# A change to a kernel

A Trainium2 kernel in raw Bass. Each change is traced through the code before it is run; then its result is given, and at the end why.

## The inputs

From the reference program:

~~~python
kernel_name = 'mk_adaln_d2_jaxref_r8_d1f6f8'
~~~

The reference program's inputs, by name, type and shape:

~~~text
L0_attn_x: float32 [16, 512, 128]
L0_attn_in_proj_w: float32 [128, 512]
L0_attn_conv_w: float32 [4, 1, 256]
L0_attn_conv_b: float32 [256]
L0_attn_x_proj_w: float32 [256, 48]
L0_attn_dt_proj_w: float32 [16, 256]
L0_attn_dt_proj_b: float32 [256]
L0_attn_A_log: float32 [256, 16]
L0_attn_D: float32 [256]
L0_attn_out_proj_w: float32 [256, 128]
L0_ffn_gate_w: float32 [8, 128]
L0_ffn_w1: float32 [8, 128, 512]
L0_ffn_b1: float32 [8, 512]
L0_ffn_w2: float32 [8, 512, 128]
L0_ffn_b2: float32 [8, 128]
L0_c: float32 [16, 128]
L0_wmod: float32 [128, 768]
L1_attn_Wq: float32 [128, 16, 64]
L1_attn_Wk: float32 [128, 16, 64]
L1_attn_Wv: float32 [128, 16, 64]
L1_attn_Wo: float32 [16, 64, 128]
L1_attn_proj: float32 [64, 64]
L1_attn_W1: float32 [128, 512]
L1_attn_b1: float32 [512]
L1_attn_W2: float32 [512, 128]
L1_attn_b2: float32 [128]
L1_attn_ln1_g: float32 [128]
L1_attn_ln1_b: float32 [128]
L1_attn_ln2_g: float32 [128]
L1_attn_ln2_b: float32 [128]
L1_ffn_gate_w: float32 [16, 128]
L1_ffn_w1: float32 [16, 64, 128]
L1_ffn_w2: float32 [16, 128, 64]
L1_ffn_sfc1: float32 [256, 128]
L1_ffn_sfc2: float32 [256, 128]
L1_ffn_sfc3: float32 [128, 256]
L1_c: float32 [16, 128]
L1_wmod: float32 [128, 768]
~~~

## The kernel

This version passes the check below. Parts that the changes do not touch are left out, as marked.

~~~python
from contextlib import ExitStack
import concourse.bass as bass
from concourse import mybir
F32 = mybir.dt.float32
F32R = mybir.dt.float32r
BF16 = mybir.dt.bfloat16
U32 = mybir.dt.uint32
ALU = mybir.AluOpType
ACT = mybir.ActivationFunctionType
AX = mybir.AxisListType
RMAX = bass.bass_isa.ReduceOp.max
P = 128
NB, T, D = 16, 512, 128
J = T // P
# ... lines 15 to 41 left out
KEEP, KEEP_N = columns([("ident", P), ("iota", E1), ("wv", HD)])
ONCE, ONCE_N = columns([("wmod0", 6 * D), ("wmod1", 6 * D), ("c0", NB), ("c1", NB),
# ... lines 44 to 54 left out
        self.sem, self.per = sem, per
    def __call__(self, batch, n):
        return self.sem, batch * self.per + n
class Chain:
    def __init__(self, eng, signal):
        self.eng, self.step_of, self.n, self.batch = eng, signal, 0, None
# ... lines 61 to 63 left out
    def step(self, ins):
        self.n += 1
        ins.then_inc(self.step_of.sem, 1)
        self.eng.wait_ge(*self.step_of(self.batch, self.n))
# ... lines 68 to 77 left out
def hold(eng, passed):
    eng.sem_inc(passed, 1)
def norm_dve(dve, ln, src, it, passed):
    norm_stats(dve, ln, src, it, passed)
    norm_apply(dve, ln, src, it)
def norm_stats(dve, ln, src, it, passed):
# ... lines 84 to 88 left out
    hold(dve, passed)
# ... lines 90 to 92 left out
def norm_apply(dve, ln, src, it):
    dve.wait_ge(*ln.rstd(it, 1))
    for j in range(J):
        last = dve.tensor_scalar(ln.xh[:, j, :], src[:, j, :], ln.mv[:, j, 0:1], ln.rs[:, j:j + 1],
                                 ALU.subtract, ALU.mult)
    last.then_inc(ln.xhat.sem, 1)
def norm_pool(pool, ln, half, it, passed):
    pool.wait_ge(*ln.stats(it, 1))
    hold(pool, passed)
# ... lines 102 to 104 left out
def norm_pe(pe, ln, ps, ident, it):
    pe.wait_ge(*ln.xhat(it, 1))
    for j in range(J):
        last = pe.transpose(ps[:, j * P:(j + 1) * P], ln.xh[:, j, :], ident)
# ... lines 109 to 113 left out
def mid(ap, n):
    return ap.unsqueeze(1).to_broadcast([ap.shape[0], n, ap.shape[1]])
def inner(ap, m):
    return ap.unsqueeze(2).to_broadcast([ap.shape[0], ap.shape[1], m])
def adaln_depth2(nc, x, keep, once, one, up1, two, pick16, pickd, out):
    ctx = ExitStack()
    with ctx:
        held = []
        def sem(name):
            held.append(nc.alloc_semaphore(name=name))
# ... lines 124 to 136 left out
        gate_rows = nc.dram_tensor("gate_rows", (4, NB, D), F32, kind="Internal").ap()
        pq_dram = nc.dram_tensor("pq_dram", (P, HD), F32, kind="Internal").ap()
        x2_dram = nc.dram_tensor("x2_dram", (NB, P, J * D), F32, kind="Internal").ap()
        h3_dram = nc.dram_tensor("h3_dram", (NB, P, T), F32, kind="Internal").ap()
        kv_dram = nc.dram_tensor("kv_dram", (NB, P, PR * VW + 1), F32, kind="Internal").ap()
        kept = sbuf(ctx)
        keep_sb = kept("keep_sb", [P, KEEP_N])
        ident, iota, wv = (keep_sb[:, KEEP[n][0]:KEEP[n][0] + KEEP[n][1]] for n in ("ident", "iota", "wv"))
        modc = kept("modc", [P, 2, NB, 4])
# ... lines 146 to 154 left out
        with ExitStack() as part:
# ... lines 156 to 161 left out
            sc = sb("sc", [P, 2 * NB])
            gr_s = sb("gr_s", [NB, T])
            gr_m = sb("gr_m", [NB, T])
            gr = sb("gr", [NB, T])
# ... lines 166 to 168 left out
            with nc.Block() as block:
# ... lines 170 to 185 left out
                def _(act):
                    act.wait_ge(w_in, 32)
                    act.activation(sc[:, :], W("c0", 0, 2 * NB), ACT.Silu).then_inc(c_ready, 1)
# ... lines 189 to 193 left out
                def _(pe):
# ... lines 195 to 202 left out
                    for l in range(2):
                        for k, col in enumerate((0, 1, 3, 4)):
                            at = (l * 4 + k) * NB
                            last = pe.matmul(banks[6][:, at:at + NB], W(f"wmod{l}", col * D, (col + 1) * D),
                                             sc[:, l * NB:(l + 1) * NB], start=True, stop=True)
                    last.then_inc(mods, 1)
                    for l in range(2):
                        for k, col in enumerate((2, 5)):
                            at = (l * 2 + k) * D
                            last = pe.matmul(banks[7][0:NB, at:at + D], sc[:, l * NB:(l + 1) * NB],
# ... lines 213 to 215 left out
                def _(dve):
                    dve.wait_ge(mods, 1)
                    ps = banks[6][:, 0:2 * 4 * NB].rearrange("p (l k b) -> p l b k", l=2, k=4)
# ... lines 219 to 223 left out
                    gp = banks[7][0:NB, :]
                    dve.tensor_scalar(gr_s[:, :], gp, 0.0, 2.0, ALU.is_ge, ALU.mult).then_inc(chain_s, 1)
                    dve.tensor_scalar(gr_m[:, :], gp, -1.0, None, ALU.mult).then_inc(chain_s, 1)
# ... lines 227 to 231 left out
                    dve.scalar_tensor_tensor(gr[:, :], gr_s[:, :], -1.0, gr_m[:, :], ALU.add, ALU.mult)\
                       .then_inc(gr_ready, 1)
            end_part()
        with ExitStack() as part:
# ... lines 236 to 298 left out
            bmx = sb("bmx", [P, 1])
            cb = sb("cb", [P, 1])
            ncb = sb("ncb", [P, 1])
            Ek = sb("Ek", [P, J, HD])
            V = sb("V", [P, J, PR, VW])
            w_in, a_exp, a_neg, init, passed, w_high, w_low = (
# ... lines 305 to 309 left out
            (in_done, xraw, zsilu, conv, xc_ok, xdbl, dtr_ok, s_hi, s_mid, s_rem, s_remb, s_lo, dtps, dtabs, dtexp,
             dtln, dtmax, dt_ok, dtx_ok, acc0, bb, cbc, dec_ok, u_ok, scan, z_ok, accum, yz_ok, oproj, ao_ok,
             x1_ok, chainA) = (sig(n, p) for n, p in (
                 ("in_done", 4), ("xraw", 2), ("zsilu", 2), ("conv", 2), ("xc_ok", 1), ("xdbl", 1), ("dtr_ok", 1),
                 ("s_hi", 1), ("s_mid", 1), ("s_rem", 1), ("s_remb", 1), ("s_lo", 1), ("dtps", 2), ("dtabs", 2),
                 ("dtexp", 1), ("dtln", 1), ("dtmax", 2), ("dt_ok", 1), ("dtx_ok", 1), ("acc0", 1), ("bb", NS),
# ... lines 316 to 327 stand in the diff
            UPS = {2: (0, 1), 3: (2, 3), 4: (4, 5), 5: (6, 7), 6: (8, 9), 7: (10, 11), 8: (12, 13), 9: (14, 15)}
            DOWNS = {3: 0, 4: 1, 5: 2, 6: 3, 7: 4, 8: 5, 9: 6, 10: 7}
# ... lines 330 to 336 stand in the diff
            GATE = {4: 0, 5: 1}
            NORM1, TURN, SILU = 5, 6, 11
            XIN = {7: 0, 8: 1}
            CONV = {8: 0, 9: 1}
            uses = {n: [] for n in range(2, 7)}
# ... lines 342 to 344 left out
            for n, entry in enumerate(ring):
                uses[2 + n % 3].append(entry)
            for e in range(E0):
                uses[5 + e % 2].append((f"down{e}", prod_ok, e + 1))
            keys = [(f"{name}{m}", done, m + 1) for m in range(2 * J)
                    for name, done in (("k", sq_ok), ("d", ush), ("v", vc))]
            for n, entry in enumerate(keys):
# ... lines 352 to 357 stand in the diff
            def free1(pe, name, b):
                entries = uses[bank_of[name]]
                n = [entry[0] for entry in entries].index(name)
                if n > 0:
                    _, done, count = entries[n - 1]
                    pe.wait_ge(*done(b, count))
                elif not isinstance(b, int) or b > 0:
# ... lines 365 to 384 stand in the diff
                        if a is not None:
                            sp.wait_ge(*ao_ok(a, 0))
                            sp.dma_start(ga[:, :], gate_rows[0, a].partition_broadcast(P)).then_inc(ga_in.sem, 16)
                        if b is not None:
                            sp.wait_ge(*x2_ok(b, 0))
                            sp.dma_start(gb[:, :], gate_rows[1, b].partition_broadcast(P)).then_inc(gb_in.sem, 16)
                            sp.wait_ge(*x2_ok(b, 1))
                            sp.dma_start(x2_dram[b], x2[:, :, :].rearrange("p j d -> p (j d)"))\
                              .then_inc(x2_out.sem, 16)
                        if a is not None:
                            sp.dma_start(x1[:, :, :], x_v[a]).then_inc(r_in.sem, 16)
                        if b is not None:
                            sp.wait_ge(*L3.out(b, 1))
                            sp.dma_start(h3_dram[b], hT3[:, :]).then_inc(h3_out.sem, 16)
                    sweep(sp, step)
                    sp.wait_ge(*x2_out(NB, 0))
                    sp.wait_ge(*h3_out(NB, 0))
                    sp.wait_ge(*kv_out(NB, 0))
                staged = Ek[:, :, :].rearrange("p j n -> p (j n)")
                @block.scalar
                def _(act):
# ... lines 406 to 461 left out
                    def modulate2(b):
                        act.wait_ge(*L2.turned(b, 1))
                        act.wait_ge(*up(b, 0))
                        act.activation(hT2[:, :], bank1("turn2"), ACT.Identity, scale=modc[:, 0, b, 3:4],
# ... lines 466 to 468 left out
                    def gate_exp(b):
                        act.wait_ge(*lshift(b, 1))
                        act.activation(ex[:, :, :], lm[:, :, :], ACT.Exp).then_inc(lexp.sem, 1)
                    def keep_gates(b):
                        act.wait_ge(*gturn(b, 1))
                        act.wait_ge(*b2ps(b, 0))
                        act.activation(gT[:, :], bank1("gates")[:, 0:P], ACT.Copy).then_inc(gT_ok.sem, 1)
                    def relu(n, b):
# ... lines 477 to 479 left out
                        act.activation(hid[:, e % 2, f, :], bank1(f"up{n}"), ACT.Relu,
                                       bias=b1c[:, n:n + 1]).then_inc(hid_ok.sem, 1)
                    def modulate3(b):
                        act.wait_ge(*L3.turned(b, 1))
                        act.wait_ge(*vps(b, 0))
                        act.wait_ge(*h3_out(b, 0))
                        act.activation(hT3[:, :], bank1("turn3"), ACT.Identity, scale=modc[:, 1, b, 1:2],
                                       bias=modc[:, 1, b, 0:1]).then_inc(L3.out.sem, 1)
                    def key_tile(m, b):
                        j, s = divmod(m, 2)
                        act.wait_ge(*kps(b, m + 1))
                        act.wait_ge(*ssum(b, m - 1 if m >= 2 else 0))
                        if m < 2:
                            act.wait_ge(*kv_out(b, 0))
                        act.activation(sq[:, m % 2, :], bank1(f"k{m}"), ACT.Square).then_inc(sq_ok.sem, 1)
                        act.wait_ge(*vps(b, m + 1))
                        act.wait_ge(*kv(b, 0))
                        act.activation(V[:, j, 4 * s:4 * s + 4, 0:P],
                                       bank1(f"v{m}").rearrange("p (r d) -> p r d", r=4),
                                       ACT.Copy).then_inc(vc.sem, 1)
                    def key_exp(j, b):
                        act.wait_ge(*ncb_ok(b, 1))
                        act.wait_ge(*ush(b, 2 * J))
                        act.activation(Ek[:, j, :], Ek[:, j, :], ACT.Exp, bias=ncb[:, 0:1]).then_inc(kf.sem, 1)
                    def keep_sums(b):
                        act.wait_ge(*kv(b, 1))
                        act.wait_ge(*ssum(b, 2 * J))
                        act.wait_ge(*kv_out(b, 0))
                        for n, (first, count) in enumerate(((0, 3), (3, 3), (6, 2))):
                            act.activation(kvs[:, first * VW:(first + count) * VW],
                                           banks[5 + n][:, 0:count * VW], ACT.Copy).then_inc(kvs_ok.sem, 1)
# ... lines 511 to 518 stand in the diff
                                for q in UPS.get(slot, ()):
                                    relu(2 * q, b)
                                    relu(2 * q + 1, b)
                                if slot == GATES:
                                    keep_gates(b)
                                for m in KEYS.get(slot, ())[:1]:
                                    key_tile(m, b)
                            if a is not None and slot + 1 <= NS - 1:
                                decay(slot + 1, a)
                            if b is not None and slot == NORM2:
                                modulate2(b)
                            if b is not None and slot == NORM3:
                                modulate3(b)
                            if n is not None and slot == NS:
                                split_x(n)
                            if b is not None:
                                for m in KEYS.get(slot, ())[1:]:
                                    key_tile(m, b)
                            if a is not None and slot in GATE:
                                silu_z(GATE[slot], a)
                            if n is not None:
                                if slot == TURN:
                                    modulate1(n)
                                if slot in XIN:
                                    keep_x(XIN[slot], n)
                                if slot == SILU:
                                    silu_x(n)
                        if n is not None:
                            round_rest(n)
                            magnitude(0, n)
                            magnitude(1, n)
                            softplus(n)
                        if b is not None:
                            for j in range(J):
                                key_exp(j, b)
# ... lines 554 to 560 stand in the diff
                def _(pool):
                    pool.memset(xpad[:, :, 0:PAD], 0.0).then_inc(init, 1)
                    pool.memset(V[:, :, :, P:VW], 1.0).then_inc(init, 1)
# ... lines 564 to 578 left out
                    def second_residual(b):
                        pool.wait_ge(*fadd(b, E0))
                        pool.wait_ge(*gb_in(b, 16))
                        pool.tensor_tensor(facc[:, :, :], facc[:, :, :], mid(gb[:, :], J), ALU.mult)\
                            .then_inc(x2m.sem, 1)
                        pool.wait_ge(*x2m(b, 1))
                        pool.wait_ge(*x2_out(b, 0))
# ... lines 586 to 606 stand in the diff
                                    add_expert(PRODS[slot], b)
                                if slot == max(PRODS):
                                    second_residual(b)
                                if slot == NORM3:
                                    norm_pool(pool, L3, half, b, passed)
                            if n is not None and slot == NORM1:
                                norm_pool(pool, L1, half, n, passed)
                            if a is not None and slot > 0:
                                add_state(slot - 1, a)
                        if a is not None:
                            norm_pool(pool, L2, half, a, passed)
                        if b is not None:
                            largest_key(b)
                    sweep(pool, step)
                @block.tensor
                def _(pe):
                    pe.wait_ge(w_in, 48)
                    pe.wait_ge(w_low, E0)
                    def turn1(a, n):
                        if a is not None:
                            pe.wait_ge(*zsilu(a, G))
                        norm_pe(pe, L1, banks[7], ident, n)
# ... lines 629 to 649 left out
                    def spread(k, which, a):
# ... lines 651 to 657 left out
                        pe.matmul(banks[which][:, :], pick_sb[:, at:at + 1].to_broadcast([96, P]), S[0:96, :],
                                  start=True, stop=True).then_inc((cbc if which else bb).sem, 1)
                    def out_proj(a):
                        free1(pe, "oproj", a)
                        pe.wait_ge(*yz_ok(a, 1))
                        for j in range(J):
                            for g in range(G):
                                last = pe.matmul(bank1("oproj")[:, j * D:(j + 1) * D], yz[:, g, j * P:(j + 1) * P],
                                                 outw[:, g, :], start=(g == 0), stop=(g == G - 1))
                        last.then_inc(oproj.sem, 1)
                    def turn2(a):
                        free1(pe, "turn2", a)
                        norm_pe(pe, L2, banks[bank_of["turn2"]], ident, a)
                    def gate_logits(a, b):
                        pe.wait_ge(*kvs_ok(b, 0))
# ... lines 673 to 679 left out
                    def turn_gates(b):
                        pe.wait_ge(*gw(b, 1))
                        free1(pe, "gates", b)
                        pe.transpose(bank1("gates")[:, 0:P], gp[:, :, :].rearrange("p j e -> p (j e)"),
                                     ident).then_inc(gturn.sem, 1)
# ... lines 685 to 688 left out
                    def ups(q, b):
                        for n in range(2 * q, 2 * q + 2):
                            e, f = divmod(n, FC)
                            free1(pe, f"up{n}", b)
                            first = e * FF + f * P
                            split_product(pe, bank1(f"up{n}"), (w1_high[:, first:first + P],
                                                                w1_low[:, first:first + P]),
                                          (hT2h[:, :], hT2l[:, :])).then_inc(up.sem, 1)
                    def downs(e, b):
                        pe.wait_ge(*hid_ok(b, FC * (e + 1)))
                        free1(pe, f"down{e}", b)
                        for j in range(J):
                            for f in range(FC):
                                last = pe.matmul(bank1(f"down{e}")[:, j * D:(j + 1) * D],
# ... lines 703 to 705 left out
                    def turn3(b):
                        free1(pe, "turn3", b)
                        norm_pe(pe, L3, banks[bank_of["turn3"]], ident, b)
                    def key_tile(m, b):
                        j, s = divmod(m, 2)
                        if m == 0:
                            pe.wait_ge(*L3.out(b, 1))
                        for name, w, done in (("k", wk, kps), ("d", pk[:, :], dps), ("v", wv, vps)):
# ... lines 714 to 719 stand in the diff
                            free1(pe, "kv1", b)
                            pe.wait_ge(*facc0(b, 1))
                            if a is not None:
                                pe.wait_ge(*zsilu(a, G))
                            if n is not None:
                                pe.wait_ge(*xraw(n, G))
                            pe.wait_ge(*vc(b, 2 * J))
                        pe.wait_ge(*kf(b, j + 1))
                        for pr in range(PR):
                            at = (pr % 3) * VW
                            last = pe.matmul(banks[5 + pr // 3][:, at:at + VW],
                                             Ek[:, j, pr * P:(pr + 1) * P], V[:, j, pr, :],
                                             start=(j == 0 and pr % 3 == 0), stop=(j == J - 1),
# ... lines 733 to 739 stand in the diff
                                spread(k, 1, a)
                            tiles = KEYS.get(slot, ()) if b is not None else ()
# ... lines 742 to 759 stand in the diff
                                key_tile(m, b)
                            if b is not None:
                                if slot in DOWNS:
# ... lines 763 to 781 left out
                                    else:
                                        pe.wait_ge(*xraw(n, XIN[slot]))
                                    in_proj(XIN[slot], n)
# ... lines 785 to 801 stand in the diff
                    dve.wait_ge(a_exp, 1)
                    dve.tensor_scalar(aneg[:, :, :], aneg[:, :, :], -1.0, None, ALU.mult).then_inc(a_neg, 1)
                    dve.wait_ge(init, 3)
# ... lines 805 to 809 left out
                    cA, cB = Chain(dve, chainA), Chain(dve, chainB)
                    def convolve(g, n):
# ... lines 812 to 815 left out
                        cA.step(dve.tensor_scalar(cv[:, g, :], xpad[:, g, PAD:], convw[:, g, PAD:],
                                                  convb[:, g:g + 1], ALU.mult, ALU.add))
                        for k in range(PAD):
                            ins = dve.scalar_tensor_tensor(cv[:, g, :], xpad[:, g, k:k + T],
                                                           convw[:, g, k:k + 1], cv[:, g, :],
                                                           ALU.mult, ALU.add)
# ... lines 822 to 842 left out
                    def softplus(a):
# ... lines 844 to 847 left out
                        dve.tensor_tensor(dtx[:, :, :], dt[:, :, :], xc[:, :, :], ALU.mult).then_inc(dtx_ok.sem, 1)
                        dve.wait_ge(*dtx_ok(a, 1))
                        dve.wait_ge(*oproj(a, 0))
                    def state_input(k, a):
                        dve.wait_ge(*bb(a, k + 1))
                        dve.wait_ge(*scan(a, G * k))
                        dve.tensor_tensor(u[:, :, :], dtx[:, :, :], mid(banks[0][:, :], G), ALU.mult)\
                           .then_inc(u_ok.sem, 1)
                    def scans(k, a):
                        dve.wait_ge(*u_ok(a, k + 1))
                        dve.wait_ge(*z_ok(a, k))
                        for g in range(G):
                            dve.wait_ge(*dec_ok(a, G * k + g + 1))
                            dve.tensor_tensor_scan(h[:, g, :], dec[:, k % 2, g, :], u[:, g, :], 0.0,
                                                   ALU.mult, ALU.add).then_inc(scan.sem, 1)
                    def weigh(k, a):
# ... lines 864 to 866 left out
                        dve.tensor_tensor(zz[:, k % 2, :, :], h[:, :, :], mid(banks[1][:, :], G), ALU.mult)\
                           .then_inc(z_ok.sem, 1)
                    def gated(a):
                        dve.wait_ge(*accum(a, NS))
                        dve.wait_ge(*zsilu(a, G))
                        dve.tensor_tensor(yz[:, :, :], acc[:, :, :], zs[:, :, :], ALU.mult).then_inc(yz_ok.sem, 1)
                    def first_residual(a, b, n):
# ... lines 874 to 880 left out
                        dve.tensor_tensor(ao[:, :, :], bank1("oproj").rearrange("p (j d) -> p j d", j=J),
                                          mid(ga[:, :], J), ALU.mult).then_inc(ao_ok.sem, 1)
# ... lines 883 to 885 left out
                    def gates(b):
                        dve.wait_ge(*logits(b, 1))
                        lg = banks[7][:, 0:J * E0].rearrange("p (j e) -> p j e", j=J)
                        hold(dve, passed)
# ... lines 890 to 892 left out
                        hold(dve, passed)
# ... lines 894 to 897 left out
                        cB.step(dve.tensor_tensor(oh[:, :, :], mid(iota[:, 0:E0], J),
                                                  idx[:, :, 0:1].to_broadcast([P, J, E0]), ALU.is_equal))
                        dve.wait_ge(*lexp(b, 0))
                        dve.tensor_tensor(lm[:, :, :], lg, m8[:, :, 0:1].to_broadcast([P, J, E0]),
                                          ALU.subtract).then_inc(lshift.sem, 1)
                        dve.wait_ge(*lexp(b, 1))
                        cB.step(dve.tensor_reduce(esum[:, :], ex[:, :, :], AX.X, ALU.add))
# ... lines 905 to 907 left out
                        dve.tensor_tensor(gp[:, :, 0:E0], oh[:, :, :], inner(erec[:, :], E0),
                                          ALU.mult).then_inc(gw.sem, 1)
# ... lines 910 to 915 left out
                    def weighted(e, b):
                        dve.wait_ge(*down(b, e + 1))
                        dve.wait_ge(*fadd(b, e - 1 if e >= 2 else 0))
                        dve.tensor_tensor(prod[:, e % 2, :, :],
                                          bank1(f"down{e}").rearrange("p (j d) -> p j d", j=J),
                                          gp[:, :, e:e + 1].to_broadcast([P, J, D]), ALU.mult)\
                           .then_inc(prod_ok.sem, 1)
                    def key_tile(m, b):
                        j, s = divmod(m, 2)
                        dash = bank1(f"d{m}").rearrange("p (h k) -> p h k", h=8)
                        dve.wait_ge(*sq_ok(b, m + 1))
                        dve.tensor_reduce(ssq[:, m, :], sq[:, m % 2, :].rearrange("p (h k) -> p h k", h=8),
                                          AX.X, ALU.add).then_inc(ssum.sem, 1)
                        dve.wait_ge(*dps(b, m + 1))
                        cB.step(dve.tensor_reduce(mxs[:, m:m + 1], dash, AX.XY, ALU.max))
                        dve.wait_ge(*ssum(b, m + 1))
                        dve.wait_ge(*kv(b, 0))
# ... lines 933 to 939 stand in the diff
                            k = slot - 1
                            if b is not None and slot == 0 and a is None:
# ... lines 942 to 944 left out
                            if b is not None and slot == min(UPS):
# ... lines 946 to 949 left out
                            if b is not None:
                                if slot in PRODS:
                                    weighted(PRODS[slot], b)
                                if slot == NORM3:
                                    dve.wait_ge(*x2_ok(b, 1))
                                    norm_stats(dve, L3, x2, b, passed)
                                    if n is not None:
                                        dve.wait_ge(*L1.turned(n, 1))
                                for m in KEYS.get(slot, ())[:0 if slot == KEYS_FROM else 1]:
                                    key_tile(m, b)
                            if n is not None and slot == NORM1:
                                dve.wait_ge(*x_in(n, 16))
                                norm_stats(dve, L1, xs, n, passed)
# ... lines 963 to 966 left out
                            if b is not None and a is not None and slot == NORM2:
# ... lines 968 to 974 left out
                            if b is not None:
                                if slot == LOGITS:
# ... lines 977 to 979 left out
                                for m in KEYS.get(slot, ())[0 if slot == KEYS_FROM else 1:]:
                                    key_tile(m, b)
                            if n is not None:
                                if slot == NORM1:
                                    norm_apply(dve, L1, xs, n)
# ... lines 985 to 994 stand in the diff
                            positive(0, n)
                            positive(1, n)
                        if a is not None:
                            first_residual(a, b, n)
                            dve.wait_ge(*x1_ok(a, 1))
                            norm_stats(dve, L2, x1, a, passed)
# ... lines 1001 to 1004 left out
        sweep_two(nc, ctx, sem, sig, sbuf, banks, pair, ident, iota, wv, pq_dram, modc, ones, half, mxrun, nmx, two, pickd,
                  gate_rows, x2_dram, h3_dram, kv_dram, out_v)
def sweep_two(nc, ctx, sem, sig, sbuf, banks, pair, ident, iota, wv, pq_dram, modc, ones, half, mxrun, nmx, two, pickd,
              gate_rows, x2_dram, h3_dram, kv_dram, out_v):
    with ExitStack() as part:
# ... lines 1010 to 1081 left out
        w_in, init, nmx_ok, passed, w_high, w_low = (
# ... lines 1083 to 1115 left out
        def make_ring(uses, first, size):
            place = {name: n for n, (name, _, _) in enumerate(uses)}
            def bank(name):
                return banks[first + place[name] % size]
            def free(pe, name, b):
                n = place[name]
                if n >= size:
                    _, done, count = uses[n - size]
                    pe.wait_ge(*done(b, count))
                else:
                    back = max(k for k in range(len(uses)) if k % size == n % size)
                    _, done, _ = uses[back]
# ... lines 1128 to 1139 left out
        def sweep(eng, step):
# ... lines 1141 to 1143 left out
            with eng.Fori(2, NB - 1) as i:
                step(i, i - 1, i + 1)
            step(NB - 1, NB - 2, None)
            step(None, NB - 1, None)
        with nc.Block() as block:
            @block.sync
            def _(sp):
# ... lines 1151 to 1173 left out
                with sp.Fori(2, NB - 1) as i:
# ... lines 1175 to 1177 left out
                for d in (NB - 2, NB - 1):
                    load_feed(d)
                    store(d)
                sp.wait_ge(*res_out(NB, 0))
            @block.scalar
            def _(act):
# ... lines 1184 to 1253 left out
                def step(c, d, n):
                    for slot in range(SLOTS):
                        chunks = XQ.get(slot, ()) if d is not None else ()
                        if c is not None and slot < M:
                            square(slot, c)
                        if d is not None and slot == 0:
                            first_norm(d)
                        for q in chunks[:1]:
                            tanh(q, d)
                        if c is not None and slot < M:
                            feature(slot, c)
                        if d is not None and slot == GATES:
                            gates(d)
                        if d is not None and slot == DISPATCH:
                            keep_dispatch(d)
                        if c is not None and at_slot(slot, 1) is not None:
                            keep_features(at_slot(slot, 1), c)
                        if d is not None:
                            for f in WF.get(slot, ()):
                                elu(f, d)
                            if slot == NORM7:
                                modulate(d)
                        for q in chunks[1:]:
                            tanh(q, d)
                        if c is not None and at_slot(slot, 3) is not None:
                            keep_quotient(at_slot(slot, 3), c)
                        if n is not None and slot == HALVES:
                            key_halves(n)
                    if n is not None:
                        keys(n)
                sweep(act, step)
            @block.gpsimd
            def _(pool):
                pool.memset(kvb[:, :, :], 0.0).then_inc(init, 1)
                pool.memset(disp[:, :, :, :], 0.0).then_inc(init, 1)
                pool.tensor_scalar(nmx[:, :], mxrun[:, :], -1.0, None, ALU.mult).then_inc(nmx_ok, 1)
                pool.wait_ge(w_in, 48)
                def step(c, d, n):
                    if d is not None:
                        pool.wait_ge(*gab_in(d, 32))
                        pool.wait_ge(*x3_ok(d, 0))
                        pool.tensor_tensor(gg[:, :], g2, gab[:, 0, :], ALU.mult)
                        pool.tensor_tensor(gbe[:, :], be2, gab[:, 0, :], ALU.mult).then_inc(gg_ok.sem, 1)
                        pool.wait_ge(*gg_ok(d, 1))
                        pool.wait_ge(*x2_in(d, 16))
                        pool.tensor_tensor(x2[:, :, :], x2[:, :, :], mid(gbe[:, :], J), ALU.add).then_inc(t6b.sem, 1)
                        norm_pool(pool, L6, half, d, passed)
                        pool.wait_ge(*L6.xhat(d, 1))
                        pool.tensor_tensor(t6[:, :, :], L6.xh[:, :, :], mid(gg[:, :], J), ALU.mult).then_inc(t6a.sem, 1)
                        pool.wait_ge(*t6a(d, 1))
                        pool.wait_ge(*t6b(d, 1))
                        pool.wait_ge(*ob_ok(d, 0))
                        pool.wait_ge(*L7.xhat(d, 0))
                        pool.tensor_tensor(x3[:, :, :], x2[:, :, :], t6[:, :, :], ALU.add).then_inc(x3_ok.sem, 1)
                        norm_pool(pool, L7, half, d, passed)
                    if c is not None:
                        norm_pool(pool, L5, half, c, passed)
                    if d is not None:
                        pool.wait_ge(*fin(d, 1))
                        pool.wait_ge(*res_out(d, 0))
                        pool.tensor_tensor(ob[:, :, :], x3[:, :, :], fo[:, :, :], ALU.add).then_inc(ob_ok.sem, 1)
                sweep(pool, step)
            @block.tensor
            def _(pe):
# ... lines 1318 to 1337 left out
                def residual(c):
                    pe.wait_ge(*L5.xhat(c, 0))
                    for j in range(J):
                        pe.matmul(banks[4][:, j * D:(j + 1) * D], h3[:, j * P:(j + 1) * P], ident,
                                  start=(j == 0), stop=False, skip_group_check=True)
                def turn_features(m, c):
                    freeC(pe, f"t{m}", c)
                    pe.wait_ge(*qe(c, m + 1))
                    for k in range(4):
                        last = pe.transpose(bankC(f"t{m}")[:, k * P:(k + 1) * P],
                                            uq[:, m % 2, k * P:(k + 1) * P], ident)
# ... lines 1349 to 1359 left out
                def turn_quotient(m, c):
                    freeC(pe, f"a{m}", c)
                    pe.wait_ge(*at_ok(c, m + 1))
                    for k in range(4):
                        last = pe.transpose(bankC(f"a{m}")[:, k * P:(k + 1) * P],
                                            at[:, m % 2, k * P:(k + 1) * P], ident)
# ... lines 1366 to 1380 left out
                def feed_second(f, d):
                    if f == 0:
# ... lines 1383 to 1385 left out
                        for j in range(J):
                            pe.matmul(banks[7][:, j * D:(j + 1) * D], o1T[:, j * P:(j + 1) * P], ident,
# ... lines 1388 to 1401 left out
                def turn_dispatch(d):
                    freeD(pe, "dT", d)
                    pe.wait_ge(*disp_ok(d, 1))
                    for j in range(J):
                        last = pe.transpose(bankD("dT")[0:96, j * P:(j + 1) * P],
                                            disp[:, j, :, :].rearrange("p k e -> p (k e)"), ident)
# ... lines 1408 to 1433 left out
                def step(c, d, n):
                    for slot in range(SLOTS):
                        chunks = XQ.get(slot, ()) if d is not None else ()
                        if c is not None and slot < M:
                            query(slot, c, "q")
                        if d is not None and slot == 0:
                            freeD(pe, "turn5", d)
                            norm_pe(pe, L5, bankD("turn5"), ident, d)
# ... lines 1442 to 1451 left out
                        if d is not None:
                            for f in WF.get(slot, ()):
                                feed_first(f, d)
                            for q in DOWN.get(slot, ()):
# ... lines 1456 to 1458 left out
                        if d is not None and slot == NORM7:
                            freeD(pe, "turn7", d)
                            norm_pe(pe, L7, bankD("turn7"), ident, d)
# ... lines 1462 to 1469 left out
                        if d is not None:
                            for f in WD.get(slot, ()):
# ... lines 1472 to 1486 left out
            def _(dve):
# ... lines 1488 to 1504 left out
                def sum_keys(c):
                    dve.wait_ge(*h3_in(c, 16))
                    dve.wait_ge(*hsb(c, 0))
                    dve.tensor_reduce(hsum[:, :], h3[:, :], AX.X, ALU.add).then_inc(hsum_ok.sem, 1)
                    dve.wait_ge(*hsum_ok(c, 1))
                    dve.wait_ge(*vsps(c, 0))
                    dve.tensor_scalar(hsB[:, :], ones[:, :], hsum[:, 0:1], None, ALU.mult).then_inc(hsb.sem, 1)
                def exponent(m, c):
# ... lines 1513 to 1515 left out
                    dve.tensor_reduce(qs[:, :], qsqb[:, m % 2, :].rearrange("p (h k) -> p h k", h=8),
                                      AX.X, ALU.add).then_inc(qss.sem, 1)
                    dve.wait_ge(*qd(c, m + 1))
                    cC.step(dve.tensor_reduce(qm[:, :], dash, AX.X, ALU.max))
                    cC.step(dve.scalar_tensor_tensor(nb[:, :], qs[:, :], -DIAG, qm[:, :], ALU.mult, ALU.subtract))
# ... lines 1521 to 1523 left out
                def keys(c):
# ... lines 1525 to 1529 left out
                    for k in range(2):
                        r = slice(k * DH, (k + 1) * DH)
                        dve.scalar_tensor_tensor(kvb[r, :, k * HW:k * HW + DH], kvw[r, :, r], sfac[r, 0:1], ev[r, :, r],
                                                 ALU.mult, ALU.add)
                        last = dve.tensor_scalar(kvb[r, :, k * HW + DH:(k + 1) * HW], kvw[r, :, P:VW], sfac[r, 0:1],
                                                 T * EPS_FEAT, ALU.mult, ALU.add)
                    last.then_inc(kvb_ok.sem, 1)
                def quotient(m, c):
# ... lines 1538 to 1544 left out
                    dve.tensor_tensor(at[:, m % 2, :].rearrange("p (b h k) -> p b h k", b=2, h=4),
                                      heads[:, :, :, 0:DH], rds.unsqueeze(3).to_broadcast([P, 2, 4, DH]),
                                      ALU.mult).then_inc(at_ok.sem, 1)
# ... lines 1548 to 1556 left out
                def gates(d):
                    lg = bankD("lg")[:, 0:J * E1].rearrange("p (j e) -> p j e", j=J)
                    dve.wait_ge(*lg_ok(d, 1))
                    hold(dve, passed)
# ... lines 1561 to 1563 left out
                    hold(dve, passed)
# ... lines 1565 to 1570 left out
                    for k, oh in enumerate((oh1, oh2)):
                        cD.step(dve.tensor_tensor(oh[:, :, :], mid(iota[:, 0:E1], J),
                                                  idx[:, :, k:k + 1].to_broadcast([P, J, E1]), ALU.is_equal))
# ... lines 1574 to 1576 left out
                    cD.step(dve.tensor_tensor(gw2[:, :], gex[:, :], gw1[:, :], ALU.mult))
                    cD.step(dve.tensor_tensor(oh1[:, :, :], oh1[:, :, :], inner(gw1[:, :], E1), ALU.mult))
                    cD.step(dve.tensor_tensor(oh2[:, :, :], oh2[:, :, :], inner(gw2[:, :], E1), ALU.mult))
                    dve.wait_ge(*dtp(d, 0))
                    dve.tensor_tensor(disp[:, :, :, 0:E1], oh1[:, :, :].unsqueeze(2).to_broadcast([P, J, 3, E1]),
                                      oh2[:, :, :].unsqueeze(2).to_broadcast([P, J, 3, E1]), ALU.add)\
# ... lines 1583 to 1591 left out
                def silu(q, d):
                    dve.wait_ge(*th_ok(d, q + 1))
                    dve.wait_ge(*hm_ok(d, q - 1 if q >= 2 else 0))
                    dve.scalar_tensor_tensor(sl[:, q % 2, :], th[:, q % 2, :], 1.0, bankD(f"x{q}")[:, :],
                                             ALU.add, ALU.mult).then_inc(sl_ok.sem, 1)
# ... lines 1597 to 1600 left out
                    dve.scalar_tensor_tensor(hm[:, q, :], sl[:, q % 2, :], 0.5, bankD(f"y{q}")[:, :],
                                             ALU.mult, ALU.mult).then_inc(hm_ok.sem, 1)
                def step(c, d, n):
# ... lines 1604 to 1649 left out
                    if d is not None:
                        dve.wait_ge(*mo(d, 1))
                        dve.wait_ge(*ob_ok(d, 0))
                        dve.tensor_tensor(fo[:, :, :], ffn, mid(gab[:, 1, :], J), ALU.mult).then_inc(fin.sem, 1)
# ... lines 1654 to 1656 left out
def kernel(**inputs):
# ... lines 1658 to 1677 left out
    ident = np.eye(P, dtype=np.float32)
# ... lines 1679 to 1726 left out
~~~

## The check

Each version is built for the chip and then run in the instruction-level simulator with its race detector on. The run must end, and the outputs must be finite and agree with the reference within bounds. A version can fail by a data race, a semaphore race, a deadlock, NaN or inf, wrong values, a read of memory that it has not written, or a refusal by the build. The simulator fills memory that was never written with NaN and refuses most reads of bytes that still belong to an earlier tile.

## Change 1, to the kernel above

~~~diff
--- before.py
+++ after.py
@@ -316,12 +316,12 @@
                  ("cbc", NS), ("dec_ok", 2 * NS), ("u_ok", NS), ("scan", 2 * NS), ("z_ok", NS), ("accum", NS),
                  ("yz_ok", 1), ("oproj", 1), ("ao_ok", 1), ("x1_ok", 1), ("chainA", G * (TAPS - 1))))
             (logits, lshift, lexp, gw, gturn, gT_ok, b2ps, facc0, up, hid_ok, down, prod_ok, fadd, x2m, x2_ok,
-             kps, dps, vps, sq_ok, ssum, ush, vc, bmx_ok, call, ncb_ok, mxr, kvc, kf, kv, kvs_ok, chainB) = (
+             kps, dps, vps, sq_ok, ssum, ush, vc, bmx_ok, mxb, call, ncb_ok, mxr, kvc, kf, kv, kvs_ok, chainB) = (
                 sig(n, p) for n, p in (
                     ("logits", 1), ("lshift", 1), ("lexp", 1), ("gw", 1), ("gturn", 1), ("gT_ok", 1), ("b2ps", 1),
                     ("facc0", 1), ("up", E0 * FC), ("hid_ok", E0 * FC), ("down", E0), ("prod_ok", E0), ("fadd", E0),
                     ("x2m", 1), ("x2_ok", 1), ("kps", 2 * J), ("dps", 2 * J), ("vps", 2 * J), ("sq_ok", 2 * J),
-                    ("ssum", 2 * J), ("ush", 2 * J), ("vc", 2 * J), ("bmx_ok", 1), ("call", 1), ("ncb_ok", 1),
+                    ("ssum", 2 * J), ("ush", 2 * J), ("vc", 2 * J), ("bmx_ok", 1), ("mxb", 1), ("call", 1), ("ncb_ok", 1),
                     ("mxr", 1), ("kvc", 1), ("kf", J), ("kv", 1), ("kvs_ok", 3), ("chainB", 5 + 2 * J)))
             SLOTS = NS + 2
             END = SLOTS - 1
@@ -330,7 +330,7 @@
             PRODS = {slot + 1: e for slot, e in DOWNS.items()}
             GATES = 3
             before_gates = 2 * sum(len(qs) for slot, qs in UPS.items() if slot <= GATES)
-            NORM2, LOGITS = 1, 2
+            NORM2, LOGITS, LATE_SUMS = 1, 2, 2
             NORM3 = 12
             KEYS_FROM = 13
             KEYS = {13: (0, 1), 14: (2, 3), 15: (4, 5), 16: (6, 7)}
@@ -352,6 +352,7 @@
                 uses[2 + (n + 3) % 5].append(entry)
             for n in range(2):
                 uses[5 + n].append((f"kv{n}", kvs_ok, n + 1))
+            uses[4].append(("largest", call, 1))
             bank_of = {entry[0]: n for n, entries in uses.items() for entry in entries}
             def bank1(name):
                 return banks[bank_of[name]][:, :]
@@ -365,20 +366,21 @@
                     _, done, count = entries[-1]
                     pe.wait_ge(*done(b - 1, count))
             def sweep(eng, step):
-                step(None, None, 0)
-                step(0, None, 1)
-                step(1, 0, 2)
-                with eng.Fori(2, NB - 1) as i:
-                    step(i, i - 1, i + 1)
-                step(NB - 1, NB - 2, None)
-                step(None, NB - 1, None)
+                step(None, None, 0, None)
+                step(0, None, 1, None)
+                step(1, 0, 2, None)
+                step(2, 1, 3, 0)
+                with eng.Fori(3, NB - 1) as i:
+                    step(i, i - 1, i + 1, i - 2)
+                step(NB - 1, NB - 2, None, NB - 3)
+                step(None, NB - 1, None, NB - 2)
             with nc.Block() as block:
                 @block.sync
                 def _(sp):
                     sp.dma_start(one_sb[:, :], one).then_inc(w_in, 16)
                     sp.dma_start(pick_sb[:, :], pick16).then_inc(w_in, 16)
                     sp.dma_start(Ek[:, :, :].rearrange("p j n -> p (j n)"), up1).then_inc(w_in, 16)
-                    def step(a, b, n):
+                    def step(a, b, n, y):
                         if n is not None:
                             sp.wait_ge(*L1.xhat(n, 0))
                             sp.dma_start(xs[:, :, :], x_v[n]).then_inc(x_in.sem, 16)
@@ -511,8 +513,10 @@
                         act.wait_ge(*kvs_ok(b, 3))
                         act.wait_ge(*kvc(b, 1))
                         act.dma_start(kv_dram[b], kvs[:, :]).then_inc(kv_out.sem, 16)
-                    def step(a, b, n):
+                    def step(a, b, n, y):
                         for slot in range(END):
+                            if y is not None and slot == LOGITS:
+                                keep_sums(y)
                             if b is not None:
                                 if slot == LOGITS:
                                     gate_exp(b)
@@ -554,7 +558,7 @@
                         if n is not None:
                             decay(0, n)
                             skip(n)
-                        if b is not None:
+                        if b is not None and a is None:
                             keep_sums(b)
                     sweep(act, step)
                 @block.gpsimd
@@ -586,21 +590,14 @@
                         pool.wait_ge(*L3.xhat(b, 0))
                         pool.tensor_tensor(x2[:, :, :], x1[:, :, :], facc[:, :, :], ALU.add).then_inc(x2_ok.sem, 1)
                     def largest_key(b):
-                        pool.wait_ge(*bmx_ok(b, 1))
-                        pool.wait_ge(*kf(b, 0))
-                        pool.wait_ge(*kvc(b, 0))
-                        hold(pool, passed)
-                        pool.partition_all_reduce(cb[:, :], bmx[:, :], P, RMAX).then_inc(call.sem, 1)
                         pool.wait_ge(*call(b, 1))
-                        hold(pool, passed)
-                        pool.tensor_scalar(ncb[:, :], cb[:, :], -1.0, None, ALU.mult).then_inc(ncb_ok.sem, 1)
                         pool.wait_ge(*mxr(b, 0))
                         hold(pool, passed)
                         pool.tensor_scalar(mxrun[:, :], mxrun[:, :], cb[:, 0:1], None, ALU.max).then_inc(mxr.sem, 1)
                         pool.wait_ge(*kv_out(b, 0))
                         hold(pool, passed)
                         pool.tensor_copy(kvs[:, PR * VW:], cb[:, :]).then_inc(kvc.sem, 1)
-                    def step(a, b, n):
+                    def step(a, b, n, y):
                         for slot in range(END):
                             if b is not None:
                                 if slot in PRODS:
@@ -714,6 +711,11 @@
                             free1(pe, f"{name}{m}", b)
                             pe.matmul(bank1(f"{name}{m}"), hT3[:, j * P:(j + 1) * P],
                                       w[:, s * T:(s + 1) * T], start=True, stop=True).then_inc(done.sem, 1)
+                    def largest_key(b):
+                        pe.wait_ge(*bmx_ok(b, 1))
+                        free1(pe, "largest", b)
+                        pe.matmul(bank1("largest")[:, 0:P], bmx[:, 0:1].to_broadcast([P, P]), ident,
+                                  start=True, stop=True).then_inc(mxb.sem, 1)
                     def key_sums(j, a, b, n):
                         if j == 0:
                             free1(pe, "kv0", b)
@@ -733,7 +735,7 @@
                                              skip_group_check=True)
                         if j == J - 1:
                             last.then_inc(kv.sem, 1)
-                    def step(a, b, n):
+                    def step(a, b, n, y):
                         for slot in range(END):
                             k = slot - 1
                             if a is not None and k > 0:
@@ -742,18 +744,23 @@
                             if b is not None:
                                 if slot == min(UPS):
                                     pe.wait_ge(*h2_low(b, 1))
+                                for q in UPS.get(slot, ()):
+                                    ups(q, b)
                                 if slot == LOGITS:
                                     gate_logits(a, b)
-                                for q in UPS.get(slot, ()):
-                                    ups(q, b)
                                 if slot == GATES:
                                     turn_gates(b)
                             for m in tiles[:1]:
                                 key_tile(m, b)
                             if a is not None and 0 < k + 1 < NS:
                                 spread(k + 1, 0, a)
+                            if y is not None and slot == 0:
+                                for j in range(LATE_SUMS, J - 1):
+                                    key_sums(j, None, y, None)
                             if b is not None and slot == NORM2:
                                 turn2(b)
+                            if y is not None and slot == NORM2:
+                                key_sums(J - 1, None, y, None)
                             if n is not None and slot == NS:
                                 x_proj(a, n)
                             for m in tiles[1:]:
@@ -785,17 +792,16 @@
                         if n is not None:
                             dt_proj(0, a, n)
                             dt_proj(1, a, n)
+                        if b is not None:
+                            largest_key(b)
                         if a is not None:
                             out_proj(a)
-                        if b is not None:
-                            key_sums(0, a, b, n)
-                            key_sums(1, a, b, n)
                         if n is not None:
                             spread(0, 0, n)
                             spread(0, 1, n)
                         if b is not None:
-                            key_sums(2, a, b, n)
-                            key_sums(3, a, b, n)
+                            for j in range(J if a is None else LATE_SUMS):
+                                key_sums(j, a, b, n)
                     sweep(pe, step)
                 @block.vector
                 def _(dve):
@@ -933,7 +939,7 @@
                         dve.scalar_tensor_tensor(
                             Ek[:, j, s * T:(s + 1) * T].rearrange("p (h k) -> p h k", h=8),
                             inner(ssq[:, m, :], DH), -DIAG, dash, ALU.mult, ALU.add).then_inc(ush.sem, 1)
-                    def step(a, b, n):
+                    def step(a, b, n, y):
                         cA.begin(n)
                         cB.begin(b)
                         for slot in range(END):
@@ -985,10 +991,18 @@
                                 if slot in CONV:
                                     convolve(CONV[slot], n)
                         if b is not None:
-                            dve.wait_ge(*call(b, 0))
+                            dve.wait_ge(*mxb(b, 0))
                             dve.tensor_reduce(bmx[:, :], mxs[:, :], AX.X, ALU.max).then_inc(bmx_ok.sem, 1)
                         if n is not None:
                             split_low(n)
+                        if b is not None:
+                            dve.wait_ge(*mxb(b, 1))
+                            dve.wait_ge(*mxr(b, 0))
+                            dve.wait_ge(*kvc(b, 0))
+                            dve.tensor_reduce(cb[:, :], bank1("largest")[:, 0:P], AX.X, ALU.max).then_inc(call.sem, 1)
+                            dve.wait_ge(*call(b, 1))
+                            dve.wait_ge(*kf(b, 0))
+                            dve.tensor_scalar(ncb[:, :], cb[:, :], -1.0, None, ALU.mult).then_inc(ncb_ok.sem, 1)
                         if a is not None:
                             gated(a)
                         if n is not None:
~~~

### Trace

1. The diff, in order.
 a. New signal `mxb`, one per batch.
 b. `LATE_SUMS = 2` beside `NORM2 = 1`, `LOGITS = 2`.
 c. `uses[4]` gains `("largest", call, 1)`, a use of bank 4.
 d. `sweep` passes a fourth index `y`, one batch behind `b`; every `step` takes it.
 e. ACT: `keep_sums(y)` at slot 2 ahead of `gate_exp(b)`; the tail call remains only when `a is None`.
 f. Pool: `largest_key` loses its all-reduce, the `ncb` write and three of its waits.
 g. PE: `largest_key` broadcasts `bmx` against `ident` into bank 4.
 h. PE slot 2: the `ups` loop now stands before `gate_logits(a, b)`.
 i. PE: `key_sums` 2 and 3 of `y` go to slots 0 and 1 of the next step; the tail order changes.
 j. DVE: waits on `mxb`, reduces bank 4 into `cb`, writes `ncb`.

2. Index d. Trips are (None,None,0,None), (0,None,1,None), (1,0,2,None), (2,1,3,0), loop i=3..14 with y=i-2, then (15,14,None,13) and (None,15,None,14). Batch 0's late sums run in the fourth step; batch 14's in the last. Batch 15 has `a is None`, so all J=4 sums and `keep_sums(15)` run in its own tail. Each batch is kept exactly once.

3. Late sums, banks 5 to 7. Does another PE write reach these banks between sum 1 and sum 3? The ring entries go to `uses[2 + n % 3]`, banks 2 to 4; `spread` writes banks 0 and 1. `gate_logits` uses bank 7 and opens with `pe.wait_ge(*kvs_ok(b, 0))`, which covers all three copies of y. The downs in banks 5 and 6 start at slot 3. In `key_sums`, `start` is set only for j=0 at pr 0, 3 and 6, once per bank, so the later trips accumulate. Bits survive, since the Trainium skill states that only TensorE changes them. This place holds.

4. Ek and V lifetime. DVE and ACT write them from slot 13, behind `kv(b, 0)`, which counts y's final sum. PE's late sums wait on `kf(y, 3)` and `kf(y, 4)`. Closed.

5. `cb`, `ncb`, `kvs`. DVE waits `mxr(b, 0)` and `kvc(b, 0)` before rewriting `cb`, so both Pool readers of the previous batch are done. `ncb` waits `call(b, 1)` and `kf(b, 0)`, the latter covering the earlier exps. Pool's new `cb` reads wait `call(b, 1)`. The last column of `kvs` waits `kv_out(b, 0)`, the previous batch's DMA, issued by ACT at slot 2 of this step. Closed.

6. Bank 4 and `bmx`. Keys n=4,9,14,19 land in bank 4; n=19 is d6, done at `ush` count 7. `free1(pe, "largest", b)` waits on that. The next batch's first bank 4 user waits `call(b-1, 1)` through `entries[-1]`. The bank is read by VectorE in a single PSUM input, which is legal. `bmx` is rewritten behind `mxb(b, 0)`. Operands are [128,1] broadcast to [128,128] and `ident`: the output row holds every partition's value. Closed.

7. Tail ordering. DVE issues `bmx`, `split_low(n)`, then waits `mxb(b, 1)`. PE issues `dt_proj` twice, then `largest_key`. Could `dt_proj` need a later DVE result? Its body is left out; `split_low` still precedes the wait, and nothing printed makes it depend on `positive`. No fault is shown.

8. The swap in h. Take the first step with a b: (1, 0, 2, None), slot 2. PE runs `for q in UPS.get(slot, ()): ups(q, b)` with `UPS[2] = (0, 1)`, so n = 0, 1, 2, 3: up0 to up3, each behind `free1(pe, f"up{n}", b)`. Only after them does it reach `gate_logits(a, b)`.

9. How many of these four can be issued without ACT? The ups live in `ring`, and `uses[2 + n % 3].append(entry)` gives three banks. Four products into three banks means that at least two share one. With consecutive entries, up3 shares up0's bank. The construction of `ring` is left out, but `before_gates = 2 * sum(...)` = 8 places eight ups ahead of `gates`, so up0 to up3 are not separated by it. `free1` for up3 waits on the done signal of the entry before it in that bank. For an up, the reader is `relu`, which increments `hid_ok`; so up3 waits `hid_ok(0, 1)` = 1.

10. Who raises `hid_ok`? ACT, in `relu(n, b)`. ACT's slot 2 text is `if slot == LOGITS: gate_exp(b)`, and then `for q in UPS.get(slot, ()): relu(2 * q, b)`. So `gate_exp(0)` stands ahead of `relu(0, 0)` on the same in-order stream, and its first line is `act.wait_ge(*lshift(b, 1))`.

11. Who raises `lshift`? DVE in `gates(b)`, after `dve.wait_ge(*logits(b, 1))`. The logits are PE's product in `gate_logits`, which now follows up3 on PE. Can PE go past its wait? The Trainium skill says matmuls start and complete in program order; only weight loads are pulled ahead, and a wait on the stream holds what follows it.

12. The ring of waits is therefore: PE at up3 needs `hid_ok` 1; ACT at `gate_exp` needs `lshift` 1; DVE at `gates` needs `logits` 1; PE issues those logits after up3. Previously `gate_logits` preceded `ups`, so logits came out, ACT passed `gate_exp`, and relu freed the bank. No relu for batch 0 exists earlier: slot 2 is `min(UPS)`.

13. Could the first batch escape because `free1` skips at b=0? That branch applies only when the entry is first in its bank; up3 has up0 before it, so `n > 0` and the wait is issued for batch 0 also.

14. Weighing: steps 2 to 6 close and step 7 shows no fault. The cycle in step 12 holds for every schedule, and no printed instruction breaks it. The expected result is a stop at slot 2 of the third step, before any output. The one remaining doubt is the left-out build of `ring`.

Verdict before the run: it deadlocks (chance of passing: 5 in 100).

### Result

The version deadlocked.

~~~text
DeadlockException: Deadlock detected!
simulate(): machine quiescent with 12 timeline(s) still parked — deadlock:
  Core 0: PE waits for ACT, ACT waits for DVE, DVE waits for PE.
  The program has branches, so an instruction said to be still to come may never run.
  Core 0: PE is stuck at I-2557 (Matmult, kernel.py:111): hid_ok (Sem178) is 0 and must be >= 1. ACT I-408 (Activation, kernel.py:482) would add 1, but comes 2 instructions after I-405, where ACT is stuck; 159 more instructions would add to it.
  Core 0: ACT is stuck at I-405 (Activation, kernel.py:473): lshift (Sem170) is 0 and must be >= 1. DVE I-5454 (TensorTensor, kernel.py:907) would add 1, but comes 13 instructions after I-5438, where DVE is stuck; 4 more instructions would add to it.
  Core 0: DVE is stuck at I-5438 (EventSemaphore, just before kernel.py:897): logits (Sem169) is 0 and must be >= 1. PE I-2566 (Matmult, kernel.py:674) would add 1, but comes 7 instructions after I-2557, where PE is stuck; 4 more instructions would add to it.
  Core 0: PL is stuck at I-1891 (EventSemaphore, just before kernel.py:574): z_ok (Sem162) is 18 and must be >= 19. DVE I-5476 (TensorTensor, kernel.py:873) would add 1, but comes 24 instructions after I-5
~~~

## Trying a fix

Step 12 found this ring. The message matches: PE has `hid_ok` 0 of 1, ACT at line 473 has `lshift` 0 of 1, DVE has `logits` 0 of 1, whose matmul comes 7 instructions after PE's stop. The Pool entry, `z_ok` 18 of 19, is cut off.

~~~diff
--- before.py
+++ after.py
@@ -745,8 +745,8 @@
                                 if slot == min(UPS):
                                     pe.wait_ge(*h2_low(b, 1))
+                                if slot == LOGITS:
+                                    gate_logits(a, b)
                                 for q in UPS.get(slot, ()):
                                     ups(q, b)
-                                if slot == LOGITS:
-                                    gate_logits(a, b)
                                 if slot == GATES:
                                     turn_gates(b)
~~~

With `gate_logits` ahead of `ups`, DVE and ACT reach `relu` without needing up3. In later steps the logits wait for `keep_sums(y)`, which stands before `gate_exp(b)` on ACT and needs `kv` from PE slot 1, so no new ring closes. The late sums and the matmul maximum stay. The risk is a second fault in the rearranged tail, where `dt_proj` now precedes `largest_key` and its body is left out. Chance of passing: 85 in 100.

The patched version passed the check.

The run confirms that with the logits back ahead of `ups` no wait stays closed, and that the rearranged tail ends; it was not run on a chip. The patch cures the fault. It gives up part h: slot 2's four ups again stand behind `gate_logits`, and so behind `keep_sums(y)`. In the forecast, "DVE and ACT reach `relu`" is true of ACT alone. Late sums and the bank 4 maximum stay.

## Why change 1 failed

Each engine takes its waits in program order. The Trainium skill calls ScalarE and VectorE strict FIFO and keeps TensorE's matmuls in order, so a chip would hang too (not run). Before the change, PE had issued the logits before any up could wait for a bank, so ACT always got past `gate_exp` to the relus that free the banks.

The trace in hindsight. Steps 8 to 12 decided it, and the message bears them out.

Step 9 took up0 to up3 as consecutive in `ring`, whose construction is left out; the wait on `hid_ok` agrees with that. Step 7 left open whether `dt_proj` needs a later DVE result. The patched version keeps the changed tail order and passed, so that doubt brings no deadlock in the simulator. Steps 2 to 6, on the late sums, `cb` and bank 4, met no contradiction in that pass.

To carry over. When one engine's work is reordered around a bank ring, list every wait for a bank that now stands before the moved instruction, whether the bank's last use is one of the products issued there or an earlier one. For each, check that the increment it waits for does not itself need the moved result, directly or through another engine. More products than banks make such a wait certain, but fewer can also meet one.
